# A change to a kernel

A Trainium2 kernel in raw Bass. Each change is traced through the code before it is run; then its result is given, and at the end why.

## The inputs

From the reference program:

~~~python
kernel_name = 'mk_pixart_seq_d2_seqx_r8_5bef21'
~~~

The reference program's inputs, by name, type and shape:

~~~text
x: float32 [4, 512, 128]
cond_1024: float32 [4, 128]
ctx_768: float32 [4, 32, 96]
L0_xcond_ln1_w: float32 [128]
L0_xcond_ln1_b: float32 [128]
L0_xcond_g1_w: float32 [128, 128]
L0_xcond_g1_b: float32 [128]
L0_xcond_b1_w: float32 [128, 128]
L0_xcond_b1_b: float32 [128]
L0_xcond_ln2_w: float32 [128]
L0_xcond_ln2_b: float32 [128]
L0_xcond_g2_w: float32 [128, 128]
L0_xcond_g2_b: float32 [128]
L0_xcond_b2_w: float32 [128, 128]
L0_xcond_b2_b: float32 [128]
L0_xcond_sa_wq: float32 [128, 1024]
L0_xcond_sa_wkv: float32 [128, 2048]
L0_xcond_sa_wo: float32 [1024, 128]
L0_xcond_sa_bo: float32 [128]
L0_xcond_ca_lnc_w: float32 [96]
L0_xcond_ca_lnc_b: float32 [96]
L0_xcond_ca_wq: float32 [128, 1024]
L0_xcond_ca_wkv: float32 [96, 2048]
L0_xcond_ca_wo: float32 [1024, 128]
L0_xcond_ca_bo: float32 [128]
L0_xcond_ff_w1: float32 [128, 512]
L0_xcond_ff_b1: float32 [512]
L0_xcond_ff_w2: float32 [512, 128]
L0_xcond_ff_b2: float32 [128]
L1_xcond_n1_w: float32 [128, 256]
L1_xcond_n1_b: float32 [256]
L1_xcond_n2_w: float32 [128, 256]
L1_xcond_n2_b: float32 [256]
L1_xcond_n3_w: float32 [128, 256]
L1_xcond_n3_b: float32 [256]
L1_xcond_q1: float32 [128, 1024]
L1_xcond_k1: float32 [128, 1024]
L1_xcond_v1: float32 [128, 1024]
L1_xcond_o1_w: float32 [1024, 128]
L1_xcond_o1_b: float32 [128]
L1_xcond_q2: float32 [128, 1024]
L1_xcond_k2: float32 [96, 1024]
L1_xcond_v2: float32 [96, 1024]
L1_xcond_o2_w: float32 [1024, 128]
L1_xcond_o2_b: float32 [128]
L1_xcond_ff_w1: float32 [128, 1024]
L1_xcond_ff_b1: float32 [1024]
L1_xcond_ff_w2: float32 [512, 128]
L1_xcond_ff_b2: float32 [128]
~~~

## The kernel

This version passes the check below. Parts that the changes do not touch are left out, as marked.

~~~python
from contextlib import ExitStack
import numpy as np
import concourse.bass as bass
from concourse import mybir
F32 = mybir.dt.float32
F32R = mybir.dt.float32r
ALU = mybir.AluOpType
ACT = mybir.ActivationFunctionType
AX_X = mybir.AxisListType.X
B, N, D = 4, 512, 128
H, DH = 16, 64
J, CD = 32, 96
P = 128
QT = N // P
KT = N // P
MID = H * DH
PAIRS = H // 2
FC = 4
TILES = 2 * QT
# ... lines 20 to 22 left out
S_BANKS = 2
P_SLOTS = 12
# ... lines 25 to 29 left out
KEEP = [("wo", PAIRS * D), ("f2", FC * D)]
CTXW = [("ck", MID), ("cv", MID)]
N_COLS = (8 + FC, 6 + 2 * FC)
N_ROWS = (3 * D + 2 * CD, 3 * D)
def spans(parts):
    out, at = {}, 0
    for name, n in parts:
# ... lines 37 to 42 stand in the diff
    return variant != "last", variant != "first"
def make_plan(rope, variant):
    own, prev = shape(variant)
# ... lines 46 to 107 stand in the diff
        return EVACUATE[step[2]]
    return "av"[step[1] % 2]
SIGNALS = {
    "pj_full": lambda s: s[0] in ("turn", "v", "q", "k", "r", "cq", "gate", "up"),
    "acc_full": lambda s: (s[0] == "out" and s[1] == QT - 1) or (s[0] == "cout" and s[1] == QT - 1)
    or (s[0] == "fout" and s[1] == FC - 1),
    "chain": lambda s: CHAIN * (s[0] == "norm"),
    "xn_made": lambda s: s[0] == "norm",
    "h_full": lambda s: s[0] == "turn",
    "h_hi_made": lambda s: s[0] == "turn",
    "h_lo_made": lambda s: s[0] == "turn",
    "v_act": lambda s: s[0] == "v" and s[1] % 2 == 0,
    "v_dve": lambda s: s[0] == "v" and s[1] % 2 == 1,
    "shuffled": lambda s: s[0] == "rot_cq",
# ... lines 122 to 129 stand in the diff
    "t_full": lambda s: s[0] in ("t", "ct"),
    "pt_act": lambda s: s[0] in ("t_copy", "ct_copy") and evacuator(s) == "a",
    "pt_dve": lambda s: s[0] in ("t_copy", "ct_copy") and evacuator(s) == "v",
    "recip_made": lambda s: s[0] == "recip",
    "r_in_made": lambda s: s[0] == "recip",
    "r_made": lambda s: s[0] == "r",
    "av_done": lambda s: s[0] == "av",
# ... lines 137 to 141 left out
    "c_max": lambda s: s[0] == "cs",
    "c_sub": lambda s: s[0] == "cs",
    "c_exp": lambda s: s[0] == "cexp",
    "c_summed": lambda s: s[0] == "csum",
    "c_inv": lambda s: s[0] == "csum",
    "c_norm": lambda s: s[0] == "csum",
# ... lines 148 to 158 stand in the diff
            first, full = (sum(int(count(s)) for s in plans[v]) for v in ("first", "full"))
            self.per_pass[name] = (first, full)
    def before(self, name):
        first, full = self.per_pass[name]
        if self.variant == "first":
# ... lines 164 to 181 stand in the diff
    with ExitStack() as top:
        def sb(name, shape, dt=F32, stack=top):
            return stack.enter_context(nc.sbuf_tensor(name, shape, dt))
        ident = sb("ident", [P, P])
        arena = sb("arena", [P, 20, N])
        probs = arena[:, 0:P_SLOTS, :]
        probsT = arena[:, P_SLOTS:P_SLOTS + 8, :]
# ... lines 189 to 197 left out
        k_hi = sb("k_hi", [P, 2, 2, N], F32R)
        k_lo = sb("k_lo", [P, 2, 2, N], F32R)
# ... lines 200 to 206 left out
        c_probs = sb("c_probs", [P, 2, N])
        c_probsT = sb("c_probsT", [P, 2, N])
# ... lines 209 to 226 left out
        def bank(name):
            return top.enter_context(nc.psum_tensor(name, [P, N], F32))
        s_bank = [bank(f"s_bank{i}") for i in range(S_BANKS)]
        acc_bank = bank("acc_bank")
        t_bank = [bank(f"t_bank{i}") for i in range(2)]
        pj_bank = [bank(f"pj_bank{i}") for i in range(2)]
        o_bank = bank("o_bank")
        for li in range(2):
            with ExitStack() as lay:
# ... lines 236 to 241 left out
                f2 = lsb("f2", [P, FC, D])
                cols = lsb("cols", [P, N_COLS[li]])
# ... lines 244 to 251 left out
                    env["rot_b"] = lsb("rot_b", [P, 2, N])
                    env["cqT"] = lsb("cqT", [P, 2, N])
# ... lines 254 to 256 left out
                    env["cqT"] = lsb("cqT", [P, 4, N])
# ... lines 258 to 279 left out
def setup(nc, li, rope, e, ctx_in, cond_in, tables, w128, w96, colp, rowp):
    raw, ident, v_sb, oT, condT = e["raw"], e["ident"], e["v_sb"], e["oT"], e["condT"]
    w_hi, w_lo, wo, f2, cols, bias_rows = e["w_hi"], e["w_lo"], e["wo"], e["f2"], e["cols"], e["bias_rows"]
    vecs, vw = e["vecs"], e["vw"]
    s_bank, t_bank, pj_bank, o_bank = e["s_bank"], e["t_bank"], e["pj_bank"], e["o_bank"]
    acc_bank = e["acc_bank"]
# ... lines 286 to 292 left out
        elif name in setup_at:
# ... lines 294 to 309 left out
    with ExitStack() as st:
# ... lines 311 to 326 left out
        def _(sp):
# ... lines 328 to 333 left out
            sp.dma_start(cols[:, :], colp).then_inc(small_in, 16)
# ... lines 335 to 338 left out
            sp.dma_start(wo[:, :, :].rearrange("p c d -> p (c d)"), w128[:, a:a + PAIRS * D]).then_inc(keep_in, 16)
# ... lines 340 to 358 left out
        def _(act):
# ... lines 360 to 384 left out
            if not rope:
                act.wait_ge(kw_full, 1)
                for i, bk in enumerate((s_bank[0], s_bank[1], acc_bank, o_bank)):
# ... lines 388 to 392 left out
                    ins.then_inc(kw_hi_made, 1)
        @block.vector
        def _(dve):
# ... lines 396 to 401 left out
            if rope:
# ... lines 403 to 408 left out
                dve.tensor_scalar(ctx_n, ctx_sb, e["mv"][:, 0, 0:1], e["rstd"][:, 0:1],
                                  ALU.subtract, ALU.mult).then_inc(ctx_step, 1)
# ... lines 411 to 432 left out
            else:
                for n in range(3):
                    dve.tensor_scalar(vecs[:, :, 2 * n], A[:, 8 * n:8 * n + B], cols[:, 2 * n:2 * n + 1], 1.0,
                                      ALU.add, ALU.add).then_inc(ada_step, 1)
                    dve.tensor_scalar(vecs[:, :, 2 * n + 1], A[:, 8 * n + 4:8 * n + 4 + B],
                                      cols[:, 2 * n + 1:2 * n + 2], None, ALU.add).then_inc(ada_step, 1)
            if rope:
                dve.wait_ge(kT_full, 1)
                cos, sin = (e["rope_cs"][:, i, 0:J].unsqueeze(1).broadcast_to([P, 4 * B, J]) for i in range(2))
                for i in range(2):
# ... lines 443 to 445 left out
                    dve.stream_shuffle(kT2[:, 4 * i:4 * i + 4, :].rearrange("p c n -> p (c n)"),
                                       pj_bank[i][:, :], SWAP).then_inc(kT_step, 1)
# ... lines 448 to 455 left out
            for i, (n, _) in enumerate(SPLIT[li]):
                dve.wait_ge(hi_made, i + 1)
                dve.tensor_tensor(w_lo[n][:, :], part(n), w_hi[n][:, :].bitcast(F32), ALU.subtract).then_inc(lo_made, 1)
            if not rope:
                for i, bk in enumerate((s_bank[0], s_bank[1], acc_bank, o_bank)):
# ... lines 461 to 467 left out
                    ins.then_inc(kw_lo_made, 1)
        @block.tensor
        def _(pe):
# ... lines 471 to 483 left out
            ins.then_inc(ada_full, 1)
# ... lines 485 to 487 left out
            for c in range(PAIRS):
                ins = pe.matmul(s_bank[c // 4][:, (c % 4) * P:(c % 4 + 1) * P], cv[0:CD, c * P:(c + 1) * P],
                                ctxT[0:CD, :], start=True, stop=True)
            ins.then_inc(vT_full, 1)
            for c in range(PAIRS):
                ins = pe.matmul(pj_bank[c // 4][:, (c % 4) * P:(c % 4 + 1) * P], ck[0:CD, c * P:(c + 1) * P],
                                ctxT[0:CD, :], start=True, stop=True)
            ins.then_inc(kT_full, 1)
            if not rope:
                cq = part("cq")
                for c in range(PAIRS):
                    ins = pe.transpose(t_bank[c // 4][:, (c % 4) * P:(c % 4 + 1) * P], cq[:, c * P:(c + 1) * P],
                                       ident[:, :])
                ins.then_inc(wqT_full, 1)
# ... lines 502 to 507 left out
            for odd in range(2):
                r = slice(DH * odd, DH * odd + DH)
                for c in range(PAIRS):
                    bk = (t_bank if odd else pj_bank)[c // 4]
                    ins = pe.matmul(bk[:, (c % 4) * P:(c % 4 + 1) * P], vcT[r, c, :], co[r, c, :],
                                    start=True, stop=True)
            ins.then_inc(vw_full, 1)
            if not rope:
                pe.wait_ge(ada_step, 6)
                for odd in range(2):
                    r = slice(DH * odd, DH * odd + DH)
                    for c in range(PAIRS):
                        bk = (s_bank[0], s_bank[1], acc_bank, o_bank)[2 * odd + c // 4]
                        ins = pe.matmul(bk[:, (c % 4) * P:(c % 4 + 1) * P], wqT[r, c, :], kT[r, c, :],
                                        start=True, stop=True)
                ins.then_inc(kw_full, 1)
def batch_loop(nc, li, rope, e, src, dst):
    ident, v_sb, oT, probs, probsT = e["ident"], e["v_sb"], e["oT"], e["probs"], e["probsT"]
    h_f, xn, h_hi, h_lo = e["h_f"], e["xn"], e["h_hi"], e["h_lo"]
    h2_f, xn2, h2_hi, h2_lo = e["h2_f"], e["xn2"], e["h2_hi"], e["h2_lo"]
    q_hi, q_lo, k_hi, k_lo = e["q_hi"], e["q_lo"], e["k_hi"], e["k_lo"]
# ... lines 529 to 533 left out
    cols, bias_rows, cqT, c_probs, c_probsT = e["cols"], e["bias_rows"], e["cqT"], e["c_probs"], e["c_probsT"]
    w_hi, w_lo, wo, f2 = e["w_hi"], e["w_lo"], e["wo"], e["f2"]
    s_bank, t_bank, pj_bank = e["s_bank"], e["t_bank"], e["pj_bank"]
    o_bank, acc_bank = e["o_bank"], e["acc_bank"]
    plans = {v: make_plan(rope, v) for v in ("first", "full", "last")}
    with ExitStack() as st:
        def sem(name):
            return st.enter_context(nc.semaphore(f"l{li}_{name}"))
        S = {name: sem(name) for name in SIGNALS}
        x_loaded, x_new_free = sem("x_loaded"), sem("x_new_free")
        def passes(eng, run):
            run(Pass(plans, "first", 0))
            with eng.Fori(1, B) as b:
# ... lines 547 to 568 stand in the diff
        block = st.enter_context(nc.Block())
        @block.sync
        def _(sp):
            rows = "b (t p) d -> b p t d"
            flat = "b p t d -> (b p) t d"
            sp.sem_inc(x_new_free, 16)
            sp.dma_start(x_sb[:, :, :], src.rearrange(rows, p=P)[0]).then_inc(x_loaded, 16)
            sp.wait_ge(S["bias0_made"], 1)
            sp.dma_start(x_sb[:, :, :], src.rearrange(rows, p=P)[1]).then_inc(x_loaded, 16)
# ... lines 578 to 584 left out
            for b in (B - 2, B - 1):
                sp.wait_ge(S["added"], 3 * b + 3)
                sp.dma_start(dst.rearrange(rows, p=P)[b], x_new[:, :, :]).then_inc(x_new_free, 16)
            sp.wait_ge(x_new_free, 16 * (B + 1))
        @block.gpsimd
        def _(pool):
            def bias(w, n):
                pool.wait_ge(S["xn_made"], w.at("xn_made", "norm", n))
                if n == 0 and w.prev:
                    pool.wait_ge(S["added"], w.at("added", "res", 0))
                x, out, made = (x_sb, x_res, "bias0_made") if n == 0 else (x_new, x_new, "biased")
                pool.tensor_tensor(out[:, :, :], x[:, :, :], bias_rows[:, n, :].unsqueeze(1).broadcast_to([P, QT, D]),
# ... lines 597 to 609 stand in the diff
                pool.tensor_tensor(r_in[:, :, :, :].rearrange("p t h d -> p h t d"),
                                   recips[:, :].rearrange("p (h t) -> p h t", h=2).unsqueeze(3).broadcast_to(shape4),
                                   e["ones"][:, 0:1].unsqueeze(2).unsqueeze(3).broadcast_to(shape4),
                                   ALU.mult).then_inc(S["r_in_made"], 1)
            def cross_norm(w, u):
                pool.wait_ge(S["c_inv"], w.at("c_inv", "csum", u))
                p4 = c_probs[:, u % 2, :].rearrange("p (h k) -> p h k", k=J)
# ... lines 617 to 631 left out
        def _(pe):
            def claim(w, *step):
                old = w.ring(PJ_KINDS, step)[1]
# ... lines 635 to 641 left out
            def turn_norm(w, n):
                pe.wait_ge(S["xn_made"], w.at("xn_made", "norm", n))
                claim(w, "turn", n)
                x = xn if n == 0 else xn2
                for t in range(QT):
                    ins = pe.transpose(pj(w, "turn", n)[:, t * P:(t + 1) * P], x[:, t, :], ident[:, :])
                ins.then_inc(S["pj_full"], 1)
            def project(w, step, weight, chunk):
                norm = {"q": 0, "k": 0, "cq": 1, "f": 2}[weight]
                pe.wait_ge(S["h_lo_made"], w.at("h_lo_made", "turn", norm))
                claim(w, *step)
                cs = slice(chunk * P, chunk * P + P)
# ... lines 654 to 656 left out
            def values(w, j):
                half, kt = j // KT, j % KT
                pe.wait_ge(S["h_lo_made"], w.at("h_lo_made", "turn", 0))
                claim(w, "v", j)
                ts, cs = slice(kt * P, kt * P + P), slice(half * N, half * N + N)
                three(pj(w, "v", j)[:, :], h_hi[:, ts], h_lo[:, ts], w_hi["v"][:, cs], w_lo["v"][:, cs]
                      ).then_inc(S["pj_full"], 1)
            def recip_rows(w, p):
                pe.wait_ge(S["r_in_made"], w.at("r_in_made", "recip", p))
                claim(w, "r", p)
                for t in range(QT):
                    ins = pe.transpose(pj(w, "r", p)[:, t * P:(t + 1) * P],
                                       r_in[:, t, :, :].rearrange("p h d -> p (h d)"), ident[:, :])
                ins.then_inc(S["pj_full"], 1)
            def claim_s(w, *step):
                old = w.ring(("s", "cs"), step)[1]
                if old:
                    if old[0] == "s":
                        pe.wait_ge(S["exp_made"], w.at("exp_made", "exp", *old[1:]))
                    else:
# ... lines 677 to 684 stand in the diff
                      k_hi[:, c % 2, head, :], k_lo[:, c % 2, head, :]).then_inc(S["s_full"], 1)
            def claim_t(w, *step):
                old = w.ring(("t", "ct"), step)[1]
                if old:
                    name = "pt_act" if evacuator(old) == "a" else "pt_dve"
                    pe.wait_ge(S[name], w.at(name, *copied(old)))
# ... lines 691 to 700 stand in the diff
                                       probs[:, tile(p, head, t), kt * P:(kt + 1) * P], ident[:, :])
                ins.then_inc(S["t_full"], 1)
            def weigh(w, p, k):
                if k == 0:
                    if p == 0:
                        pe.wait_ge(S["v_act"], w.at("v_act", "v", 2 * KT - 2))
                        pe.wait_ge(S["v_dve"], w.at("v_dve", "v", 2 * KT - 1))
                    if w.has("o", p - 1):
                        pe.wait_ge(S["o_made"], w.at("o_made", "o", p - 1))
# ... lines 710 to 716 stand in the diff
                                    probsT[:, KT * head + k, :], start=(k == 0), stop=(k == KT - 1))
                ins.then_inc(S["av_done"], 1)
            def out_rows(w, t):
                if t == 0:
                    pe.wait_ge(S["o_made"], w.at("o_made", "o", -1))
                for g in range(PAIRS):
                    ins = pe.matmul(acc_bank[:, t * P:(t + 1) * P], oT[:, g, t * P:(t + 1) * P], wo[:, g, :],
                                    start=(g == 0), stop=(g == PAIRS - 1))
                if t == QT - 1:
                    ins.then_inc(S["acc_full"], 1)
            def cross_scores(w, u):
                claim_s(w, "cs", u)
                if rope:
                    pe.wait_ge(S["rope_add"], w.at("rope_add", "rot_cq", 2 * u + 1))
                    pe.wait_ge(S["diag_made"], w.at("diag_made", "load", 0))
                    for t in range(QT):
                        for j in range(2):
                            ins = pe.matmul(s_of(w, "cs", u)[:, t * P:(t + 1) * P], cqT[:, j, t * P:(t + 1) * P],
                                            e["k_diag"][:, 2 * u + j, :], start=(j == 0), stop=(j == 1))
                    ins.then_inc(S["s_full"], 1)
                else:
                    pe.wait_ge(S["h_lo_made"], w.at("h_lo_made", "turn", 1))
# ... lines 739 to 741 left out
                    three(s_of(w, "cs", u)[:, :], h2_hi[:, ts], h2_lo[:, ts], kwh, kwl).then_inc(S["s_full"], 1)
            def turn_cross(w, u):
                pe.wait_ge(S["c_norm"], w.at("c_norm", "csum", u))
                claim_t(w, "ct", u)
                for j in range(4):
                    ins = pe.transpose(t_of(w, "ct", u)[:, j * P:(j + 1) * P],
                                       c_probs[:, u % 2, j * P:(j + 1) * P], ident[:, :])
                ins.then_inc(S["t_full"], 1)
            def cross_out(w, u):
                if u == 0:
                    pe.wait_ge(S["added"], w.at("added", "res", 0))
                name = "pt_act" if evacuator(("ct", u)) == "a" else "pt_dve"
                pe.wait_ge(S[name], w.at(name, "ct_copy", u))
                for j in range(4):
                    t, g = (j, u) if rope else (u, j)
                    first, last = (u == 0 and j == 0, u == QT - 1) if rope else (j == 0, j == 3)
                    ins = pe.matmul(acc_bank[:, t * P:(t + 1) * P], c_probsT[:, u % 2, j * P:(j + 1) * P],
                                    vw[:, bass.ds(w.b - 1, 1), g, :].rearrange("p b d -> p (b d)"),
                                    start=first, stop=last, skip_group_check=rope)
                if u == QT - 1:
                    ins.then_inc(S["acc_full"], 1)
                else:
                    ins.then_inc(S["c_done"], 1)
            def ff_out(w, i):
                if i == 0:
                    pe.wait_ge(S["added"], w.at("added", "res", 1))
# ... lines 768 to 779 stand in the diff
                    if kind == "turn":
                        turn_norm(w, i)
                    elif kind == "v":
                        values(w, i)
                    elif kind in ("q", "k", "cq"):
# ... lines 785 to 808 left out
        def blocks_out(eng, w, step):
            made = (step[0][:-5],) + step[1:]
            eng.wait_ge(S["t_full"], w.at("t_full", *made))
            bank = t_of(w, *made)[:, :]
            if step[0] == "ct_copy":
                u = step[1]
                if u >= 2:
# ... lines 816 to 831 stand in the diff
            def norm_hi(w, n):
# ... lines 833 to 843 stand in the diff
                else:
                    act.wait_ge(S["pj_full"], w.at("pj_full", x, c))
                    full = pj(w, x, c)[:, :]
# ... lines 847 to 881 stand in the diff
            def run(w):
                for step in w.plan:
                    kind, i = step[0], step[1]
                    if kind == "turn":
# ... lines 886 to 893 stand in the diff
                        act.copy(*blocks_out(act, w, step)).then_inc(S["pt_act"], 1)
                    elif kind == "r":
                        act.wait_ge(S["pj_full"], w.at("pj_full", "r", i))
                        if w.has("o", i - 1):
                            act.wait_ge(S["o_made"], w.at("o_made", "o", i - 1))
                        act.copy(r_sb[:, :], pj(w, "r", i)[:, :]).then_inc(S["r_made"], 1)
                    elif kind == "cexp":
                        act.wait_ge(S["c_sub"], w.at("c_sub", "cs", i))
                        act.activation(c_probs[:, i % 2, :], c_probs[:, i % 2, :], ACT.Exp).then_inc(S["c_exp"], 1)
# ... lines 903 to 906 left out
        def _(dve):
            def norm(w, n):
# ... lines 909 to 911 left out
                else:
                    dve.wait_ge(S["added"], w.at("added", "res", n - 1))
# ... lines 914 to 916 left out
                for t in range(QT):
                    ins = dve.bn_aggr(mv[:, t, :], stats[:, t, :])
                ins.then_inc(S["chain"], 1)
                inverse_root(dve, mv[:, :, 1], var_eps[:, :], half_var[:, :], sq[:, :], rstd[:, :], S["chain"],
                             w.at("chain", "norm", n) - CHAIN + 1)
                for t in range(QT):
                    ins = dve.tensor_scalar(out[:, t, :], x[:, t, :], mv[:, t, 0:1], rstd[:, t:t + 1],
                                            ALU.subtract, ALU.mult)
                ins.then_inc(S["xn_made"], 1)
            def scale_shift(w, n):
                f, hi, lo = (h_f, h_hi, h_lo) if n == 0 else (h2_f, h2_hi, h2_lo)
                vec = vec_own[:, 0:2] if n == 0 else vec_prev[:, 2 * n - 2:2 * n]
                dve.wait_ge(S["pj_full"], w.at("pj_full", "turn", n))
                dve.tensor_scalar(f[:, :], pj(w, "turn", n)[:, :], vec[:, 0:1], vec[:, 1:2],
                                  ALU.mult, ALU.add).then_inc(S["h_full"], 1)
                dve.wait_ge(S["h_hi_made"], w.at("h_hi_made", "turn", n))
                dve.tensor_tensor(lo[:, :], f[:, :], hi[:, :].bitcast(F32), ALU.subtract).then_inc(S["h_lo_made"], 1)
            def rotate(w, step):
# ... lines 935 to 946 stand in the diff
                shuffle = dve.stream_shuffle(b2, bank[:, :], SWAP)
                if kind == "rot_cq":
                    shuffle.then_inc(S["shuffled"], 1)
                    dve.wait_ge(S["shuffled"], w.at("shuffled", *step))
# ... lines 951 to 983 stand in the diff
                if u >= 2:
                    dve.wait_ge(S["t_full"], w.at("t_full", "ct", u - 2))
                sv = s_of(w, "cs", u)[:, :].rearrange("p (h k) -> p h k", k=J)
                dve.tensor_reduce(c_negmax[:, u, :], sv, AX_X, ALU.max, negate=True).then_inc(S["c_max"], 1)
                dve.wait_ge(S["c_max"], w.at("c_max", "cs", u))
                dve.tensor_tensor(c_probs[:, u % 2, :].rearrange("p (h k) -> p h k", k=J), sv,
                                  c_negmax[:, u, :].unsqueeze(2).broadcast_to([P, H, J]), ALU.add
# ... lines 991 to 997 left out
            def add_residual(w, n):
                dve.wait_ge(S["acc_full"], w.before("acc_full") + n + 1)
                if n == 0:
                    dve.wait_ge(S["bias0_made"], w.before("bias0_made"))
                    dve.wait_ge(x_new_free, w.b * 16)
                else:
                    dve.wait_ge(S["biased"], w.at("biased", "bias", n))
# ... lines 1005 to 1007 left out
            def run(w):
# ... lines 1009 to 1012 left out
                for step in w.plan:
                    kind, i = step[0], step[1]
                    if kind == "norm":
                        norm(w, i)
                    elif kind == "turn":
                        scale_shift(w, i)
                    elif kind == "v" and i % 2 == 1:
# ... lines 1020 to 1027 stand in the diff
                        dve.tensor_reduce(negmax[:, n % NM:n % NM + 1], s_of(w, *step)[:, :], AX_X, ALU.max,
                                          negate=True).then_inc(S["max_made"], 1)
                    elif kind in ("t_copy", "ct_copy") and evacuator(step) == "v":
                        dve.tensor_copy(*blocks_out(dve, w, step)).then_inc(S["pt_dve"], 1)
                    elif kind == "recip":
# ... lines 1033 to 1043 left out
                    elif kind == "cs":
                        cross_max(w, i)
                    elif kind == "csum":
                        cross_sum(w, i)
# ... lines 1048 to 1057 stand in the diff
            passes(dve, run)
def rope_tables():
    inv = (1.0 / np.float32(10000.0) ** (np.arange(0, DH, 2, dtype=np.float32) / np.float32(DH))).astype(np.float32)
    ang = np.arange(N, dtype=np.float32)[None, :] * inv[:, None]
# ... lines 1062 to 1107 left out
~~~

## The check

Each version is built for the chip and then run in the instruction-level simulator with its race detector on. The run must end, and the outputs must be finite and agree with the reference within bounds. A version can fail by a data race, a semaphore race, a deadlock, NaN or inf, wrong values, a read of memory that it has not written, or a refusal by the build. The simulator fills memory that was never written with NaN and refuses most reads of bytes that still belong to an earlier tile.

## Change 1, to the kernel above

~~~diff
--- before.py
+++ after.py
@@ -37,6 +37,21 @@
         out[name] = (at, n)
         at += n
     return out, at
+START = -8
+PAIR_STEPS = TILES
+T_LAG = 5
+AV_LAG = 1.5
+PAIR_TIMES = {
+    "rope": {"q": -7.5, "rot_q": -6.9, "k": -6.5, "rot_k": -5.9, "hi_q": -3.7, "lo_q": -2.9,
+             "hi_k": (-2.7, -1.7), "lo_k": (-1.9, -0.9)},
+    "plain": {"q": -7.5, "hi_q": -6.8, "lo_q": -5.9, "k": -6.5, "hi_k": (-5.8, -5.7), "lo_k": (-4.9, -4.8)},
+    "rope first": {"q": -4.8, "rot_q": -4.2, "k": -3.8, "rot_k": -3.2, "hi_q": -1.8, "lo_q": -1.4,
+                   "hi_k": (-1, -0.9), "lo_k": (-0.8, -0.7)},
+    "plain first": {"q": -4.8, "hi_q": -4.5, "lo_q": -4.3, "k": -3.8, "hi_k": (-3, -2.9), "lo_k": (-2.8, -2.7)},
+}
+V_TIMES = (-0.6, 2.6, 3.6, 5.6, 11.6, 12.6, 13.6, 19.6)
+CQ_TIMES = (0.6, 1.6)
+SLOT_GROUP = [g % 3 for g in range(H - 1)] + [1]
 EVACUATE = "aaaaaaaa"
 CHAIN = 12
 def shape(variant):
@@ -46,62 +61,56 @@
     steps = []
     def add(t, *step):
         steps.append((t, len(steps), step))
+    for p in range(-3, PAIRS):
+        if not (own if p >= 0 else prev):
+            continue
+        t = PAIR_STEPS * p
+        pair = []
+        for s in range(TILES):
+            pair += [(s, "s", p, s), (s + 0.3, "exp", p, s)]
+        at = PAIR_TIMES["rope" if rope else "plain"]
+        early = PAIR_TIMES["rope first" if rope else "plain first"] if p == 0 else at
+        for name, when in early.items():
+            if name in ("hi_k", "lo_k"):
+                pair += [(when[head], name, p, head) for head in range(2)]
+            elif rope or not name.startswith("rot"):
+                pair += [(when, name, p)]
+        for i in range(TILES):
+            pair += [(T_LAG + i + 0.1, "t", p, i), (T_LAG + i + 0.2, "t_copy", p, i)]
+        for k in range(KT):
+            pair += [(T_LAG + KT + AV_LAG + k, "av", p, k)]
+        pair += [(TILES + 1, "recip", p), (T_LAG + 7, "r", p), (T_LAG + KT + AV_LAG + 3.5, "o", p)]
+        for when, *step in pair:
+            if START <= t + when < START + PAIR_STEPS * PAIRS:
+                add(t + when, *step)
     if own:
-        add(-16, "norm", 0)
-        add(-12.5, "turn", 0)
+        add(START + 0.01, "norm", 0)
+        add(START + 2.5, "turn", 0)
         for j in range(2 * KT):
-            add(-10 + j if j < KT else -3 + 0.7 * (j - KT), "v", j)
-        add(-6, "q", 0), add(-5.9, "k", 0)
-        if rope:
-            add(-5.5, "rot_q", 0), add(-5.2, "rot_k", 0)
-        add(-4.5, "split_q", 0), add(-4, "split_k", 0)
-        add(10, "bias", 0)
-        for c in range(PAIRS):
-            for s in range(TILES):
-                add(8 * c + s, "s", c, s), add(8 * c + s + 0.3, "exp", c, s)
-            if c + 1 < PAIRS:
-                t = 8 * c
-                add(t + 0.5, "q", c + 1), add(t + 1.5, "k", c + 1)
-                if rope:
-                    add(t + 1.6, "rot_q", c + 1), add(t + 2.6, "rot_k", c + 1)
-                add(t + (3.5 if rope else 1.7), "split_q", c + 1)
-                add(t + (4.5 if rope else 2.7), "split_k", c + 1)
+            add(V_TIMES[j], "v", j)
+        add(16, "bias", 0)
     if prev:
-        add(-15.5, "av", -2, KT - 1), add(-15.4, "o", -2)
         add(-3.9, "load", 0)
-    pairs = ([-1] if prev else []) + (list(range(PAIRS - 1)) if own else [])
-    for p in pairs:
-        t = -16 if p < 0 else 8 * p + 8
-        add(t + 1.1, "recip", p), add(t + 5.4, "r", p)
-        for i in range(TILES):
-            add(t + i + 0.1, "t", p, i), add(t + i + 0.2, "t_copy", p, i)
-            if i >= 5:
-                add(t + i + 0.4, "av", p, i - 5)
-        if p < PAIRS - 2:
-            t = -7.5 if p < 0 else t + 9.3
-            add(t, "av", p, KT - 1), add(t + 0.5, "o", p)
-    if prev:
         for t in range(QT):
-            add(2 * t + 1.2, "out", t)
-        add(8.3, "res", 0)
-        add(8.4, "norm", 1), add(13.2, "turn", 1), add(9, "bias", 1)
+            add(6.5 + t, "out", t)
+        add(10.8, "res", 0), add(10.9, "norm", 1), add(14.5, "turn", 1), add(11.5, "bias", 1)
         for u in range(QT):
-            t = 18.2 + 4 * u if rope else 15 + 3 * u
+            t = 15 + 4 * u if rope else 15.5 + 3 * u
             if rope:
                 for j in range(2):
-                    add(t + 0.6 + j, "cq", 2 * u + j), add(t + 1.7 + j, "rot_cq", 2 * u + j)
-                t += 4.5
+                    add(t + CQ_TIMES[j], "cq", 2 * u + j), add(t + CQ_TIMES[j] + 0.95, "rot_cq", 2 * u + j)
+                t += 5.2
             add(t, "cs", u), add(t + 1, "cexp", u), add(t + 2, "csum", u)
             add(t + 4, "ct", u), add(t + 4.4, "ct_copy", u), add(t + 6, "cout", u)
-        t = 41 if rope else 30.9
-        add(t, "res", 1), add(t + 0.1, "norm", 2), add(t + 4.5, "turn", 2), add(t + 0.7, "bias", 2)
+        t = 39 if rope else 32
+        add(t, "res", 1), add(t + 0.1, "norm", 2), add(t + 3.5, "turn", 2), add(t + 0.7, "bias", 2)
+        t = 45.35 if rope else 37.35
         for i in range(FC):
-            t = (47.2 + 4 * i) if rope else 35 + 8 * (i // 2) + 3.3 * (i % 2)
-            add(t + 0.6, "gate", i)
+            add(t + 0.01 * i, "gate", i)
             if not rope:
-                add(t + 1, "up", i)
-            add(t + 3.6, "fout", i)
-        add(t + 4.5, "res", 2)
+                add(t + 0.01 * i, "up", i)
+            add(t + 1 + i, "fout", i)
+        add(t + 5.5, "res", 2)
     return [step for _, _, step in sorted(steps)]
 def evacuator(step):
     if step[0].startswith("t"):
@@ -122,8 +131,8 @@
     "sin_mul": lambda s: s[0] in ("rot_q", "rot_k"),
     "rope_mul": lambda s: s[0].startswith("rot"),
     "rope_add": lambda s: s[0].startswith("rot"),
-    "qk_hi": lambda s: {"split_q": 1, "split_k": 2}.get(s[0], 0),
-    "qk_lo": lambda s: {"split_q": 1, "split_k": 2}.get(s[0], 0),
+    "qk_hi": lambda s: s[0] in ("hi_q", "hi_k"),
+    "qk_lo": lambda s: s[0] in ("lo_q", "lo_k"),
     "s_full": lambda s: s[0] in ("s", "cs"),
     "max_made": lambda s: s[0] == "s",
     "exp_made": lambda s: s[0] == "exp",
@@ -148,11 +157,10 @@
     "c_done": lambda s: s[0] == "cout" and s[1] < QT - 1,
     "gelu_made": lambda s: s[0] == "gate",
     "hid_made": lambda s: s[0] == "up",
-    "f_done": lambda s: s[0] == "fout" and s[1] < FC - 1,
 }
 class Pass:
     def __init__(self, plans, variant, b):
-        self.plan, self.b, self.variant = plans[variant], b, variant
+        self.plan, self.b, self.variant, self.plans = plans[variant], b, variant, plans
         self.own, self.prev = shape(variant)
         self.per_pass = {}
         for name, count in SIGNALS.items():
@@ -164,18 +172,26 @@
             return 0
         return (self.b - 1) * full + first
     def at(self, name, *step):
-        n = 0
-        for s in self.plan:
-            n += int(SIGNALS[name](s))
-            if s == step:
-                return self.before(name) + n
-        raise KeyError(step)
+        if step not in self.plan:
+            assert self.has(*step) and self.per_pass[name][0] > 0, step
+            return self.before(name)
+        n = sum(int(SIGNALS[name](s)) for s in self.plan[:self.plan.index(step) + 1])
+        return self.before(name) + n
     def has(self, *step):
-        return step in self.plan
+        return step in self.plan or (self.prev and step[1] < 0)
     def ring(self, kinds, step):
-        these = [s for s in self.plan if s[0] in kinds]
+        these, first, full = ([s for s in plan if s[0] in kinds]
+                              for plan in (self.plan, self.plans["first"], self.plans["full"]))
+        shift = (len(full) - len(first)) % 2 if self.variant == "first" else 0
         i = these.index(step)
-        return i, (these[i - 2] if i >= 2 else None)
+        buffer = (i + shift) % 2
+        if i >= 2:
+            return buffer, these[i - 2]
+        if not self.prev:
+            return buffer, None
+        assert first[-2:] == full[-2:]
+        old = full[-1] if (len(full) - 1) % 2 == buffer else full[-2]
+        return buffer, (old[0], old[1] - PAIRS) + old[2:]
 PJ_KINDS = ("turn", "v", "q", "k", "r", "cq", "gate", "up")
 ROTATIONS = ("rot_q", "rot_k", "rot_cq")
 def build(nc, x_in, x_mid, x_out, ctx_in, cond_in, tables, w128, w96, colp, rowp):
@@ -547,22 +563,26 @@
                 run(Pass(plans, "full", b))
             run(Pass(plans, "last", B))
         def pj(w, *step):
-            return pj_bank[w.ring(PJ_KINDS, step)[0] % 2]
+            return pj_bank[w.ring(PJ_KINDS, step)[0]]
         def t_of(w, *step):
-            return t_bank[w.ring(("t", "ct"), step)[0] % 2]
+            return t_bank[w.ring(("t", "ct"), step)[0]]
         def s_of(w, *step):
-            return s_bank[w.ring(("s", "cs"), step)[0] % 2]
+            return s_bank[w.ring(("s", "cs"), step)[0]]
         def tile(p, head, qt):
-            return (p % PAIRS * TILES + head * QT + qt) % P_SLOTS
+            return SLOT_GROUP[2 * (p % PAIRS) + head] * QT + qt
         def copied(step):
             return (step[0] + "_copy",) + step[1:]
         def rotated(step):
             kind, c = step
             return cqT[:, c % 2, :] if kind == "rot_cq" else e["rot_a"][:, kind == "rot_k", :]
+        def hidden(i):
+            return (cqT, c_probs)[i // 2][:, i % 2, :] if rope else cqT[:, i, :]
         def reader(w, step):
             kind, i = step
             if kind in ("q", "k"):
-                return (("rope_mul", "rot_" + kind, i) if rope else ("qk_lo", "split_" + kind, i))
+                if rope:
+                    return "rope_mul", "rot_" + kind, i
+                return ("qk_lo", "lo_q", i) if kind == "q" else ("qk_lo", "lo_k", i, 1)
             return {"turn": ("h_full", "turn", i), "v": ("v_dve" if i % 2 else "v_act", "v", i),
                     "r": ("r_made", "r", i), "cq": ("rope_mul", "rot_cq", i),
                     "gate": ("gelu_made", "gate", i), "up": ("hid_made", "up", i)}[kind]
@@ -597,13 +617,13 @@
                                    ALU.add).then_inc(S[made], 1)
             def rope_sum(w, step):
                 pool.wait_ge(S["rope_mul"], w.at("rope_mul", *step))
-                out, swapped = rotated(step), e["rot_b"][:, w.ring(ROTATIONS, step)[0] % 2, :]
+                out, swapped = rotated(step), e["rot_b"][:, w.ring(ROTATIONS, step)[0], :]
                 if step[0] != "rot_cq":
                     pool.tensor_tensor(swapped, swapped, e["rope_cs"][:, 1, :], ALU.mult).then_inc(S["sin_mul"], 1)
                     pool.wait_ge(S["sin_mul"], w.at("sin_mul", *step))
                 pool.tensor_tensor(out, out, swapped, ALU.add).then_inc(S["rope_add"], 1)
             def spread(w, p):
-                if p >= 0 and w.has("r", p - 1):
+                if w.has("r", p - 1):
                     pool.wait_ge(S["pj_full"], w.at("pj_full", "r", p - 1))
                 pool.wait_ge(S["recip_made"], w.at("recip_made", "recip", p))
                 shape4 = [P, 2, QT, DH]
@@ -677,8 +697,8 @@
                         pe.wait_ge(S["c_sub"], w.at("c_sub", *old))
             def scores(w, c, s):
                 head, qt = s // QT, s % QT
-                if s == 0:
-                    pe.wait_ge(S["qk_lo"], w.at("qk_lo", "split_k", c))
+                if qt == 0:
+                    pe.wait_ge(S["qk_lo"], w.at("qk_lo", "lo_k", c, head))
                 claim_s(w, "s", c, s)
                 ts = slice(qt * P, qt * P + P)
                 three(s_of(w, "s", c, s)[:, :], q_hi[:, c % 2, ts], q_lo[:, c % 2, ts],
@@ -691,10 +711,7 @@
             def turn_probs(w, p, i):
                 head, kt = i // KT, i % KT
                 if kt == 0:
-                    if p < 0:
-                        pe.wait_ge(S["exp_made"], w.before("exp_made"))
-                    else:
-                        pe.wait_ge(S["exp_made"], w.at("exp_made", "exp", p, head * QT + QT - 1))
+                    pe.wait_ge(S["exp_made"], w.at("exp_made", "exp", p, head * QT + QT - 1))
                 claim_t(w, "t", p, i)
                 for t in range(QT):
                     ins = pe.transpose(t_of(w, "t", p, i)[:, t * P:(t + 1) * P],
@@ -710,7 +727,7 @@
                 for name, engine in (("pt_act", "a"), ("pt_dve", "v")):
                     mine = [i for i in (k, KT + k) if EVACUATE[i] == engine]
                     if mine:
-                        pe.wait_ge(S[name], w.before(name) if p == -2 else w.at(name, "t_copy", p, mine[-1]))
+                        pe.wait_ge(S[name], w.at(name, "t_copy", p, mine[-1]))
                 for head in range(2):
                     h = 2 * (p % PAIRS) + head
                     ins = pe.matmul(o_bank[DH * head:DH * head + DH, :], v_sb[:, k, h * DH:(h + 1) * DH],
@@ -768,12 +785,10 @@
                 pe.wait_ge(S["gelu_made" if rope else "hid_made"],
                            w.at("gelu_made", "gate", i) if rope else w.at("hid_made", "up", i))
                 for t in range(QT):
-                    ins = pe.matmul(acc_bank[:, t * P:(t + 1) * P], cqT[:, i % 2, t * P:(t + 1) * P], f2[:, i, :],
+                    ins = pe.matmul(acc_bank[:, t * P:(t + 1) * P], hidden(i)[:, t * P:(t + 1) * P], f2[:, i, :],
                                     start=(i == 0 and t == 0), stop=(i == FC - 1), skip_group_check=True)
                 if i == FC - 1:
                     ins.then_inc(S["acc_full"], 1)
-                else:
-                    ins.then_inc(S["f_done"], 1)
             def run(w):
                 for step in w.plan:
                     kind, i = step[0], step[1]
@@ -816,16 +831,14 @@
                     eng.wait_ge(S["c_done"], w.at("c_done", "cout", u - 2))
                 return c_probsT[:, u % 2, :], bank
             p, i = step[1], step[2]
-            if p == -1 and i % KT < KT - 1:
-                eng.wait_ge(S["av_done"], w.before("av_done"))
-            elif w.has("av", p - 1, i % KT):
+            if w.has("av", p - 1, i % KT):
                 eng.wait_ge(S["av_done"], w.at("av_done", "av", p - 1, i % KT))
             return probsT[:, i, :], bank
         def value_slot(eng, w, j):
             eng.wait_ge(S["pj_full"], w.at("pj_full", "v", j))
             if w.prev:
-                half1 = j >= KT
-                eng.wait_ge(S["av_done"], w.at("av_done", "av", -1, KT - 1) if half1 else w.before("av_done"))
+                last_pair = (j // KT + 1) * PAIRS // 2 - 1 - PAIRS
+                eng.wait_ge(S["av_done"], w.at("av_done", "av", last_pair, KT - 1))
             return v_sb[:, j % KT, j // KT * N:(j // KT + 1) * N]
         @block.scalar
         def _(act):
@@ -833,11 +846,11 @@
                 f, hi = (h_f, h_hi) if n == 0 else (h2_f, h2_hi)
                 act.wait_ge(S["h_full"], w.at("h_full", "turn", n))
                 act.copy(hi[:, :], f[:, :]).then_inc(S["h_hi_made"], 1)
-            def high(w, x, c):
-                if c >= 2:
+            def high(w, step):
+                kind, c = step[:2]
+                x = kind[-1]
+                if w.has("s", c - 2, TILES - 1):
                     act.wait_ge(S["s_full"], w.at("s_full", "s", c - 2, TILES - 1))
-                elif w.prev:
-                    act.wait_ge(S["s_full"], w.before("s_full"))
                 if rope:
                     act.wait_ge(S["rope_add"], w.at("rope_add", f"rot_{x}", c))
                     full = rotated((f"rot_{x}", c))
@@ -847,35 +860,25 @@
                 if x == "q":
                     act.mul(q_hi[:, c % 2, :], full, SCALE).then_inc(S["qk_hi"], 1)
                 else:
-                    for head in range(2):
-                        r = slice(DH * head, DH * head + DH)
-                        act.copy(k_hi[r, c % 2, head, :], full[r, :]).then_inc(S["qk_hi"], 1)
+                    head = step[2]
+                    rows = slice(DH * head, DH * head + DH)
+                    act.copy(k_hi[rows, c % 2, head, :], full[rows, :]).then_inc(S["qk_hi"], 1)
             def exps(w, c, s):
-                n = c * TILES + s
-                if n >= P_SLOTS:
-                    old = n - P_SLOTS
-                    act.wait_ge(S["t_full"], w.at("t_full", "t", old // TILES, old % TILES // QT * KT + KT - 1))
-                elif n == 0 and w.prev:
-                    act.wait_ge(S["t_full"], w.at("t_full", "t", -1, TILES - 1))
-                if s == 0:
-                    if w.has("recip", c - 2):
-                        act.wait_ge(S["recip_made"], w.at("recip_made", "recip", c - 2))
-                    elif w.prev:
-                        act.wait_ge(S["recip_made"], w.before("recip_made"))
+                n, head, qt = c * TILES + s, s // QT, s % QT
+                if qt == 0:
+                    old = next(g for g in range(2 * c + head - 1, -PAIRS * 4, -1)
+                               if SLOT_GROUP[g % H] == SLOT_GROUP[(2 * c + head) % H])
+                    if w.has("t", old // 2, old % 2 * KT + KT - 1):
+                        act.wait_ge(S["t_full"], w.at("t_full", "t", old // 2, old % 2 * KT + KT - 1))
+                if s == 0 and w.has("recip", c - 2):
+                    act.wait_ge(S["recip_made"], w.at("recip_made", "recip", c - 2))
                 act.wait_ge(S["max_made"], w.at("max_made", "s", c, s))
-                act.activation(probs[:, n % P_SLOTS, :], s_of(w, "s", c, s)[:, :], ACT.Exp,
+                act.activation(probs[:, tile(c, head, qt), :], s_of(w, "s", c, s)[:, :], ACT.Exp,
                                bias=negmax[:, n % NM:n % NM + 1],
                                accum_out=sums[:, c % 2, s:s + 1]).then_inc(S["exp_made"], 1)
             def gelu(w, i):
                 act.wait_ge(S["pj_full"], w.at("pj_full", "gate", i))
-                if rope:
-                    if i < 2:
-                        act.wait_ge(S["s_full"], w.at("s_full", "cs", QT - 1))
-                    else:
-                        act.wait_ge(S["f_done"], w.at("f_done", "fout", i - 2))
-                elif i >= 2:
-                    act.wait_ge(S["hid_made"], w.at("hid_made", "up", i - 2))
-                out = cqT[:, i % 2, :] if rope else cqT[:, 2 + i % 2, :]
+                out = hidden(i) if rope else (c_probs, c_probsT)[i // 2][:, i % 2, :]
                 col = 8 + i if rope else 6 + FC + i
                 act.activation(out, pj(w, "gate", i)[:, :], ACT.Gelu, bias=cols[:, col:col + 1]
                                ).then_inc(S["gelu_made"], 1)
@@ -886,8 +889,8 @@
                         norm_hi(w, i)
                     elif kind == "v" and i % 2 == 0:
                         act.copy(value_slot(act, w, i), pj(w, "v", i)[:, :]).then_inc(S["v_act"], 1)
-                    elif kind in ("split_q", "split_k"):
-                        high(w, kind[-1], i)
+                    elif kind in ("hi_q", "hi_k"):
+                        high(w, step)
                     elif kind == "exp":
                         exps(w, i, step[2])
                     elif kind in ("t_copy", "ct_copy") and evacuator(step) == "a":
@@ -935,12 +938,10 @@
                 kind, c = step
                 j, old = w.ring(ROTATIONS, step)
                 name = kind[4:]
-                a, b2, bank = rotated(step), e["rot_b"][:, j % 2, :], pj(w, name, c)
+                a, b2, bank = rotated(step), e["rot_b"][:, j, :], pj(w, name, c)
                 dve.wait_ge(S["pj_full"], w.at("pj_full", name, c))
                 if old:
                     dve.wait_ge(S["rope_add"], w.at("rope_add", *old))
-                elif w.prev:
-                    dve.wait_ge(S["rope_add"], w.before("rope_add"))
                 if kind == "rot_cq" and c >= 2:
                     dve.wait_ge(S["s_full"], w.at("s_full", "cs", c // 2 - 1))
                 dve.tensor_tensor(a, bank[:, :], e["rope_cs"][:, 0, :], ALU.mult)
@@ -951,33 +952,29 @@
                     dve.tensor_tensor(b2, b2, e["rope_cs"][:, 1, :], ALU.mult).then_inc(S["rope_mul"], 1)
                 else:
                     shuffle.then_inc(S["rope_mul"], 1)
-            def low(w, x, c):
-                dve.wait_ge(S["qk_hi"], w.at("qk_hi", f"split_{x}", c))
-                if rope:
-                    full = rotated((f"rot_{x}", c))
-                else:
-                    full = pj(w, x, c)[:, :]
+            def low(w, step):
+                kind, c = step[:2]
+                x = kind[-1]
+                dve.wait_ge(S["qk_hi"], w.at("qk_hi", "hi_" + x, *step[1:]))
+                full = rotated((f"rot_{x}", c)) if rope else pj(w, x, c)[:, :]
                 if x == "q":
                     dve.scalar_tensor_tensor(out=q_lo[:, c % 2, :], in0=full, scalar=SCALE,
                                              in1=q_hi[:, c % 2, :].bitcast(F32), op0=ALU.mult, op1=ALU.subtract
                                              ).then_inc(S["qk_lo"], 1)
                 else:
-                    for head in range(2):
-                        r = slice(DH * head, DH * head + DH)
-                        dve.tensor_tensor(k_lo[r, c % 2, head, :], full[r, :], k_hi[r, c % 2, head, :].bitcast(F32),
-                                          ALU.subtract).then_inc(S["qk_lo"], 1)
+                    head = step[2]
+                    rows = slice(DH * head, DH * head + DH)
+                    dve.tensor_tensor(k_lo[rows, c % 2, head, :], full[rows, :],
+                                      k_hi[rows, c % 2, head, :].bitcast(F32), ALU.subtract
+                                      ).then_inc(S["qk_lo"], 1)
             def invert(w, p):
-                if p < 0:
-                    dve.wait_ge(S["exp_made"], w.before("exp_made"))
-                    dve.wait_ge(S["r_in_made"], w.before("r_in_made"))
-                else:
-                    dve.wait_ge(S["exp_made"], w.at("exp_made", "exp", p, TILES - 1))
-                    if w.has("recip", p - 1):
-                        dve.wait_ge(S["r_in_made"], w.at("r_in_made", "recip", p - 1))
+                dve.wait_ge(S["exp_made"], w.at("exp_made", "exp", p, TILES - 1))
+                if w.has("recip", p - 1):
+                    dve.wait_ge(S["r_in_made"], w.at("r_in_made", "recip", p - 1))
                 dve.reciprocal(recips[:, :], sums[:, p % 2, :]).then_inc(S["recip_made"], 1)
             def divide(w, p):
                 dve.wait_ge(S["av_done"], w.at("av_done", "av", p, KT - 1))
-                dve.wait_ge(S["r_made"], w.before("r_made") if p == -2 else w.at("r_made", "r", p))
+                dve.wait_ge(S["r_made"], w.at("r_made", "r", p))
                 dve.tensor_tensor(oT[:, p % PAIRS, :], o_bank[:, :], r_sb[:, :], ALU.mult).then_inc(S["o_made"], 1)
             def cross_max(w, u):
                 dve.wait_ge(S["s_full"], w.at("s_full", "cs", u))
@@ -1020,8 +1017,8 @@
                         dve.tensor_copy(value_slot(dve, w, i), pj(w, "v", i)[:, :]).then_inc(S["v_dve"], 1)
                     elif kind.startswith("rot") and rope:
                         rotate(w, step)
-                    elif kind in ("split_q", "split_k"):
-                        low(w, kind[-1], i)
+                    elif kind in ("lo_q", "lo_k"):
+                        low(w, step)
                     elif kind == "s":
                         n = i * TILES + step[2]
                         dve.wait_ge(S["s_full"], w.at("s_full", *step))
@@ -1048,10 +1045,9 @@
                     elif kind == "up":
                         dve.wait_ge(S["pj_full"], w.at("pj_full", "up", i))
                         dve.wait_ge(S["gelu_made"], w.at("gelu_made", "gate", i))
-                        if i >= 2:
-                            dve.wait_ge(S["f_done"], w.at("f_done", "fout", i - 2))
-                        dve.scalar_tensor_tensor(out=cqT[:, i % 2, :], in0=pj(w, "up", i)[:, :],
-                                                 scalar=cols[:, 6 + i:7 + i], in1=cqT[:, 2 + i % 2, :],
+                        dve.scalar_tensor_tensor(out=hidden(i), in0=pj(w, "up", i)[:, :],
+                                                 scalar=cols[:, 6 + i:7 + i],
+                                                 in1=(c_probs, c_probsT)[i // 2][:, i % 2, :],
                                                  op0=ALU.add, op1=ALU.mult).then_inc(S["hid_made"], 1)
                     elif kind == "res":
                         add_residual(w, i)
~~~

### Trace

**Step 1. The hunks in order.**
1. New tables `PAIR_TIMES`, `V_TIMES`, `CQ_TIMES` and `SLOT_GROUP`, with lags `T_LAG = 5` and `AV_LAG = 1.5`.
2. `make_plan` is rebuilt: pairs -3..7 are cut to the window [-8, 56), and `v`, `cq`, `out`, `gate`, `up` and `fout` get new times.
3. `qk_hi`/`qk_lo` count the new steps `hi_q`, `hi_k`, `lo_q` and `lo_k`. `f_done` is removed.
4. `Pass.at`, `has` and `ring` accept steps of the pass before.
5. `pj`, `t_of`, `s_of`, `tile`, `hidden` and `reader` change: PSUM rings, prob slots, and hidden buffers in `cqT`/`c_probs`.
6. `rope_sum`, `spread`, `scores`, `turn_probs` and `weigh` get new wait arguments.
7. `ff_out`, `gelu` and `up` lose the `f_done` waits and use `hidden(i)`.
8. `blocks_out` and `value_slot` get new `av_done` targets.
9. `high`, `low`, `exps`, `invert`, `divide` and `rotate` follow the new steps.

**Step 2. Window of the pair steps.** The filter is `START <= t + when < START + PAIR_STEPS * PAIRS`, that is [-8, 56). Pair 0 (t = 0) has `s` at 0..7, `t` at 5.1..12.1 and `av` at `T_LAG + KT + AV_LAG + k` = 10.5, 11.5, 12.5, 13.5. Pair 7 has `s` at 56..63, outside, so it runs in the next pass as pair -1 at -8..-1. Pair -2 keeps `t` 3..7 at -7.9..-3.9, and pair 6 keeps `t` 0..2 at 53.1..55.1. Together they make eight, with none lost or doubled.

**Step 3. Do `ring` and `at` trip their assertions?** In full, the last `PJ_KINDS` entries are `k` 7 at 49.5 and `r` 5 at 52; gates are at 45.35 or 37.35, earlier. The first pass ends the same way, so `assert first[-2:] == full[-2:]` holds. The `s` ring ends with pair 6 in both, and the `t` ring with `t` 6,1 and 6,2. A negative step outside the plan returns `self.before(name)` after `self.has(*step)`; for `lo_k` -1 the first pass has a positive count. No build assertion is found.

**Step 4. Prob slots.** `SLOT_GROUP` is 0,1,2 repeated over 15 entries, then 1. Head 0 of the next pass uses group 0. `exps` searches back from g = -1 (group 1), -2 (2), -3 (1), -4 (0), so it waits on `t` -2, head 0, i = 3, at -7.9. Head 15 finds head 13. The largest slot is 2*4+3 = 11, below `P_SLOTS = 12`. Slots close by that `t_full` wait.

**Step 5. The v projections against `av`.** `V_TIMES = (-0.6, 2.6, 3.6, 5.6, 11.6, 12.6, 13.6, 19.6)`. In PE's plan order the nearby steps are `v` 3 at 5.6, `av` (0,0) at 10.5, `v` 4 at 11.6, `v` 5 at 12.6, `v` 6 at 13.6 and `v` 7 at 19.6.

Question: what does `av` (0,0) wait for? The unchanged lines of `weigh` read, under `k == 0` and `p == 0`:
`pe.wait_ge(S["v_act"], w.at("v_act", "v", 2 * KT - 2))`
`pe.wait_ge(S["v_dve"], w.at("v_dve", "v", 2 * KT - 1))`.
No hunk alters them: the `turn_probs` hunk ends before `weigh`, and the next starts at the `for name, engine` line.

With KT = 4 these name `v` 6 and `v` 7. In the first pass `before` returns 0. `v_act` counts j = 0, 2, 4, 6, so the wait is for 4. `v_dve` counts j = 1, 3, 5, 7, also 4.

**Step 6. Values reached at that wait.** PE has issued `values` for j = 0..3 only. ACT does `act.copy(value_slot(...)).then_inc(S["v_act"], 1)` for j = 0 and 2, so `v_act` is 2. The third increment needs `pj_full` of `v` 4, which only PE's `values(w, 4)` raises, in a later item of the same loop `for step in w.plan`. PE stands at the wait for 4 and never reaches `v` 4.

Could another engine raise `v_act`? The only increment printed is in the ACT branch `kind == "v" and i % 2 == 0`, after `value_slot` waits `pj_full`. Could the queue run the later matmul early? The Trainium skill says that TensorE may pull only weight loads ahead, while matmuls keep program order; the wait stands in that same stream. The line dispatching `av` to `weigh` is left out, but plan order governs the printed branches.

**Step 7. Was this satisfied before?** The old times put `v` 6 at -1.6 and `v` 7 at -0.9, and `av` (0,0) at 13.4, so all eight projections preceded the wait. The change moved half 1 later, which heads of pairs 4 to 7 alone need, but left the wait at pair 0.

**Step 8. Is the wait reached, or does something stop earlier?** In the first pass `turn` 0 is at -5.5, `q` -4.8, `k` -3.8, `lo_k` -0.8 and -0.7, `s` 0 at 0. `exp` 0,3 at 3.3 precedes `t` 0,0 at 5.1 on PE. Each `claim` refers two ring entries back, to earlier steps. Nothing printed stalls before 10.5.

**Step 9. Remaining places, briefly.** `gelu` without its waits: `pj_full` of a gate follows `h_lo_made` of turn 2, hence `res` 1, hence `acc_full` of `cout` 3. The reads of `cqT` by `cs`, of `c_probs` by `ct` and of `c_probsT` by `cout` are finished by then. `fout` reads of `hidden(i)` end before `res` 2, and the next pass writes these buffers only after its `res` 0. Half 0 of `v_sb` waits on `av` of pair -5, half 1 on `av` (-1, 3) at 5.5, before 11.6. `k_hi` and `k_lo` per head are covered by `lo_k` with its head index.

**Step 10. Weighing.** One fault is certain on every schedule: PE waits in the first pass for copies of projections that PE itself issues later. It applies to both layers' plans, since `V_TIMES` and the `av` times do not depend on `rope`. No race or wrong value is met earlier. The forecast is a deadlock in the first pass of layer 0, with `v_act` at 2 against 4.

Verdict before the run: it deadlocks (chance of passing: 3 in 100).

### Result

The version deadlocked.

~~~text
DeadlockException: Deadlock detected!
simulate(): machine quiescent with 16 timeline(s) still parked — deadlock:
  Core 0: PE waits for ACT, ACT waits for PE.
  The program has branches, so an instruction said to be still to come may never run.
  Core 0: PE is stuck at I-818 (EventSemaphore, just before kernel.py:733): l0_v_act (Sem139) is 2 and must be >= 4. ACT I-3350 
~~~

## Trying a fix

Steps 5 and 6 of the trace already found this: the message's PE wait, l0_v_act at 2 against 4, is `av` (0,0) waiting for `v` 6, which PE issues later. The repair must await half 0 at pair 0 and half 1 at pair 4; only `weigh` knows the pair.

~~~diff
--- before.py
+++ after.py
@@ -720,7 +720,8 @@
             def weigh(w, p, k):
                 if k == 0:
-                    if p == 0:
-                        pe.wait_ge(S["v_act"], w.at("v_act", "v", 2 * KT - 2))
-                        pe.wait_ge(S["v_dve"], w.at("v_dve", "v", 2 * KT - 1))
+                    if p in (0, PAIRS // 2):
+                        v_end = KT * (1 + 2 * p // PAIRS)
+                        pe.wait_ge(S["v_act"], w.at("v_act", "v", v_end - 2))
+                        pe.wait_ge(S["v_dve"], w.at("v_dve", "v", v_end - 1))
                     if w.has("o", p - 1):
                         pe.wait_ge(S["o_made"], w.at("o_made", "o", p - 1))
~~~

Pair 0 waits for `v` 2 and `v` 3, planned by 5.6, before `av` (0,0) at 10.5. Pair 4 waits for `v` 6 and `v` 7, by 19.6, before 42.5. Pairs -2 and -1 read half 1, awaited in the pass before. Later increments of each count follow the counted ones on one engine. The remaining risk is a fault hidden behind the early stop, in the wrapped rings, shared hidden buffers or left-out lines; the ring and slot orders checked hold. Chance of passing: 85 in 100.

The patched version passed the check.

The run confirms that the per-half waits clear the deadlock and that no second fault follows in the simulator; the patched version was not run on a chip. The patch cures the fault, adds no needless order and gives up nothing of the change. "only `weigh` knows the pair" is false: `turn_probs(w, p, i)` and `divide(w, p)` receive `p` too. `weigh` fits because it holds the `v_act` and `v_dve` waits.

## Why change 1 failed

The deciding rule is in the code: a wait must not precede, in PE's own stream, the matmul on which the awaited copy depends. The old schedule protected these lines by placing all eight projections before `av` (0, 0). The split wait is enough for the data too, since only heads from 8 up, in pairs 4 to 7, read the second half of `v_sb`. A chip would hang too (not run).

The trace in hindsight. The forecast was right. Steps 5 and 6 decided it, by setting the wait for 4 on each semaphore against the four projections issued by 10.5. Recounted, the old times of step 7 hold. Step 1 is loose in two items that do not bear on the verdict: `ff_out` loses the `f_done` increment, not a wait, and in item 6 `rope_sum` changes a buffer index and `spread` the condition that guards a wait, neither of them a wait argument. Step 6 rests partly on the left-out dispatch of `av` to `weigh`, and the result settles that doubt. Step 9's gate dispatch is also left out; the patched version's pass supports its buffers only in the simulator. The trace named no second fault, and the run of the patched version showed none.

To carry over. When a schedule table moves some producer steps later, recheck every unchanged wait that counts one of them: on an in-order engine, no increment that a wait needs may depend on a step which that same engine issues after the wait.
